# A change to a kernel

A Trainium2 kernel in raw Bass. Each change is traced through the code before it is run; then its result is given, and at the end why.

## The inputs

From the reference program:

~~~python
kernel_name = 'mk_hybrid_d1_jaxref_r8_6f90a3'
~~~

The reference program's inputs, by name, type and shape:

~~~text
L0_attn_a_x: float32 [4, 1024, 128]
L0_attn_a_w_attn: float32 [256, 128]
L0_attn_a_b_attn: float32 [256]
L0_attn_a_w_k2: float32 [128, 128]
L0_attn_a_b_k2: float32 [128]
L0_attn_a_w_proj: float32 [128, 128]
L0_attn_a_b_proj: float32 [128]
L0_attn_b_W_in: float32 [128, 512]
L0_attn_b_conv_w: float32 [256, 1, 4]
L0_attn_b_conv_b: float32 [256]
L0_attn_b_W_x: float32 [256, 96]
L0_attn_b_W_dt: float32 [64, 256]
L0_attn_b_b_dt: float32 [256]
L0_attn_b_A_log: float32 [256, 16]
L0_attn_b_D: float32 [256]
L0_attn_b_W_out: float32 [256, 128]
L0_ffn_sw1: float32 [128, 256]
L0_ffn_sw2: float32 [128, 256]
L0_ffn_sw3: float32 [256, 128]
L0_ffn_ew1: float32 [8, 128, 256]
L0_ffn_ew2: float32 [8, 128, 256]
L0_ffn_ew3: float32 [8, 256, 128]
L0_ffn_rw: float32 [128, 8]
L0_ffn_rb: float32 [8]
~~~

## The kernel

This version passes the check below. Parts that the changes do not touch are left out, as marked.

~~~python
from contextlib import ExitStack
import concourse.bass as bass
from concourse import mybir
ALU = mybir.AluOpType
ACT = mybir.ActivationFunctionType
AX = mybir.AxisListType
F32 = mybir.dt.float32
BF16 = mybir.dt.bfloat16
I32 = mybir.dt.int32
P = 128
B, T, D = 4, 1024, 128
N = B * T
HEADS, HD = 16, 8
GH = 4
GPB = HEADS // GH
GROUPS = B * GPB
BLK = T // P
PARTS = 3
COMBOS = PARTS * PARTS
KROWS = COMBOS * HD
# ... lines 21 to 24 left out
UNIT = 512
UPT = UNIT // P
ds = bass.ds
class Mem:
    def __init__(self, nc, ctx, stage):
        self.nc, self.ctx, self.stage, self.sems = nc, ctx, stage, []
    def sb(self, name, shape, dt=F32):
        return self.ctx.enter_context(self.nc.sbuf_tensor(f"{self.stage}_{name}", shape, dt))
    def ps(self, name, shape, dt=F32):
        return self.ctx.enter_context(self.nc.psum_tensor(f"{self.stage}_{name}", shape, dt))
    def sem(self, name):
        self.sems.append(self.ctx.enter_context(self.nc.semaphore(f"{self.stage}_{name}")))
        return self.sems[-1]
# ... lines 38 to 43 left out
    def pair(self, name):
        return [self.sem(f"{name}{k}") for k in range(2)]
class Turns:
    def __init__(self, eng, name, strides, room=4, first=0):
        self.eng = eng
        self.kept = {s: eng.alloc_register(f"{name}_turn_x{s}") for s in strides}
        self.scratch = [eng.alloc_register(f"{name}_value{n}") for n in range(room)]
        self.held = {}
        for s, r in self.kept.items():
            eng.reg_mov(r, s * first)
    def step(self):
        self.held = {}
        for s, r in self.kept.items():
            self.eng.reg_add(r, r, s)
    def at(self, stride, c):
        if c == 0:
            return self.kept[stride]
        if (stride, c) in self.held:
            return self.held[stride, c]
        if len(self.held) == len(self.scratch):
            r = self.held.pop(next(iter(self.held)))
        else:
            r = self.scratch[len(self.held)]
        self.held[stride, c] = r
        self.eng.reg_add(r, self.kept[stride], c)
        return r
class Linear:
    def __init__(self, turns, i, a=1, b=0):
        self.turns, self.i, self.a, self.b = turns, i, a, b
    def __mul__(self, n):
        return Linear(self.turns, self.i, self.a * n, self.b * n)
    def __add__(self, n):
        return Linear(self.turns, self.i, self.a, self.b + n)
    def __sub__(self, n):
        return self + -n
def now(v):
    return v.turns.at(v.a, v.b) if isinstance(v, Linear) else v
def constants(nc, m, dram):
    c = {}
    c["ident"] = m.sb("ident", [P, P])
# ... lines 84 to 86 left out
    c["strict"] = m.sb("strict", [P, GH, P])
    c["same_head"] = m.sb("same_head", [P, P])
    zrow = m.sb("zrow", [1, D])
    filled, made, zero_stored = m.sem("filled"), m.sem("made"), m.sem("zero_stored")
    with nc.Block() as block:
        @block.gpsimd
        def _(pool):
# ... lines 94 to 108 left out
            for d in range(HD):
                nc.gpsimd.affine_select(out=heads, in_=heads, compare_op=ALU.not_equal, fill=1.0, base=-GH * d,
                                        pattern=[[-GH * HD, GPB], [-1, GH], [0, HD]], channel_multiplier=1).then_inc(made, 1)
                pool.wait_ge(made, 6 + d)
        @block.sync
        def _(sp):
            sp.wait_ge(filled, 7)
            sp.dma_start(dram["xn"][N:N + 1, :], zrow[:]).then_inc(zero_stored, 16)
            sp.wait_ge(zero_stored, 16)
    return c
def project(nc, dram, c, a):
    with ExitStack() as ctx:
        m = Mem(nc, ctx, "proj")
        wrow = m.sb("wrow", [P, 3, P])
        wT = m.sb("wT", [P, 3, P])
        brow = m.sb("brow", [1, 3, P])
# ... lines 125 to 127 left out
        x = [m.sb(f"x{k}", [P, UPT, D]) for k in range(2)]
        stats = m.sb("stats", [P, UPT, 6])
        mv = [m.sb(f"mv{k}", [P, UPT, 2]) for k in range(2)]
        veps = m.sb("veps", [P, UPT])
        power = m.sb("power", [P, UPT])
        rstd = [m.sb(f"rstd{k}", [P, UPT]) for k in range(2)]
        xn = [m.sb(f"xn{k}", [P, UPT, D]) for k in range(2)]
# ... lines 135 to 142 stand in the diff
        w_loaded, w_turned, w_ready = m.sem("w_loaded"), m.sem("w_turned"), m.sem("w_ready")
        bias_ready, ones_ready = m.sem("bias_ready"), m.sem("ones_ready")
        veps_ready, passed = m.pair("veps"), m.sem("passed")
        x_loaded, stat, mean, rstd_ready, xn_ready = (m.pair(n) for n in ("x_loaded", "stat", "mean", "rstd", "xn_ready"))
        vp_ready, xT_made, xT_ready, mm_done = (m.pair(n) for n in ("vp_ready", "xT_made", "xT_ready", "mm_done"))
        q_ready, k_ready, ka_ready, qa_ready = (m.pair(n) for n in ("q_ready", "k_ready", "ka_ready", "qa_ready"))
        part1, rest1, part2, part3 = (m.pair(n) for n in ("part1", "rest1", "part2", "part3"))
        xn_stored, vp_stored, f_stored, parts_stored = (m.pair(n) for n in ("xn_st", "vp_st", "f_st", "parts_st"))
        def unit_of(t, i, k):
            at = ds(i * T + k * UNIT, UNIT) if not isinstance(i, int) else slice(i * T + k * UNIT, i * T + (k + 1) * UNIT)
# ... lines 153 to 155 left out
        with nc.Block() as block:
            @block.sync
            def _(sp):
                sp.dma_start(wrow[:, 0:2, :], a["w_attn"].rearrange("(j p) d -> p j d", p=P)).then_inc(w_loaded, 16)
                sp.dma_start(wrow[:, 2, :], a["w_k2"]).then_inc(w_loaded, 16)
                sp.dma_start(brow[:, 0:2, :], a["b_attn"].rearrange("(o j p) -> o j p", o=1, p=P)).then_inc(w_loaded, 16)
                sp.dma_start(brow[:, 2, :], a["b_k2"].rearrange("(o p) -> o p", o=1)).then_inc(w_loaded, 16)
                for k in range(2):
                    sp.dma_start(x[k][:], a["x"][k * UNIT:(k + 1) * UNIT, :].rearrange("(j p) d -> p j d", p=P)).then_inc(x_loaded[k], 16)
                def stores(i, k, more):
                    sp.wait_ge(xn_ready[k], i * UPT + UPT)
                    sp.dma_start(unit_of(dram["xn"], i, k), xn[k][:]).then_inc(xn_stored[k], 16)
                    if more:
                        sp.dma_start(x[k][:], unit_of(a["x"], i + 1, k)).then_inc(x_loaded[k], 16)
                    sp.wait_ge(vp_ready[k], i + 1)
                    sp.dma_start(unit_of(dram["vp"], i, k), vp[k][:].rearrange("p j h d -> p j (h d)")).then_inc(vp_stored[k], 16)
                def store_parts(i, k):
                    for s in range(PARTS):
                        sp.wait_ge((part1, part2, part3)[s][k], i + 1)
# ... lines 175 to 190 left out
            def _(dve):
                dve.wait_ge(w_loaded, 64)
                for j in range(3):
                    nc.vector.tensor_copy(bperm[:, j, :].rearrange("p (g d h) -> p g d h", g=GPB, h=GH),
                                          brow[:, j, :].rearrange("p (g h d) -> p g d h", g=GPB, h=GH)).then_inc(w_ready, 1)
                dve.wait_ge(w_turned, 1)
                nc.vector.tensor_copy(bias[:], psw[:, 3 * P:3 * P + 3]).then_inc(w_ready, 1)
                for j in range(3):
                    nc.vector.tensor_copy(wT[:, j, :].rearrange("p (g d h) -> p g d h", g=GPB, h=GH),
                                          psw[:, j * P:(j + 1) * P].rearrange("p (g h d) -> p g d h", g=GPB, h=GH)).then_inc(w_ready, 1)
                dve.wait_ge(w_ready, 7)
                nc.vector.tensor_scalar(sbias[:, 1:2], bias[:, 1:2], 1.0, None, ALU.mult).then_inc(bias_ready, 1)
                nc.vector.tensor_scalar(sbias[:, 0:1], bias[:, 0:1], SCALE, None, ALU.mult).then_inc(bias_ready, 1)
                nc.vector.tensor_scalar(sbias[:, 2:3], bias[:, 2:3], SCALE * 0.02, None, ALU.mult).then_inc(bias_ready, 1)
                def means(i, k):
                    dve.wait_ge(x_loaded[k], i * 16 + 16)
# ... lines 207 to 213 left out
                    dve.sem_inc(passed, 1)
                    for j in range(UPT):
                        nc.vector.bn_aggr(mv[k][:, j, :], stats[:, j, :]).then_inc(mean[k], 1)
                def normalise(i, k):
                    dve.wait_ge(rstd_ready[k], i + 1)
                    dve.wait_ge(xT_made[k], i)
                    dve.wait_ge(vp_ready[k], i)
                    dve.wait_ge(xn_stored[k], i * 16)
                    for j in range(UPT):
                        nc.vector.tensor_scalar(xn[k][:, j, :], x[k][:, j, :], mv[k][:, j, 0:1], rstd[k][:, j:j + 1],
                                                ALU.subtract, ALU.mult).then_inc(xn_ready[k], 1)
                def split_first(i, k):
# ... lines 226 to 239 stand in the diff
                with dve.Fori(0, B - 1) as i:
                    for k in range(2):
                        normalise(*ahead(i, k))
                        means(i + 1, k)
                        split_first(i, k)
                normalise(B - 1, 1)
                for k in range(2):
                    split_first(B - 1, k)
            @block.tensor
            def _(pe):
                pe.wait_ge(w_loaded, 64)
                for j in range(3):
                    turned = nc.tensor.transpose(psw[:, j * P:(j + 1) * P], wrow[:, j, :], c["ident"][:])
                pe.wait_ge(w_ready, 3)
                for j in range(3):
                    turned = nc.tensor.matmul(psw[:, 3 * P + j:3 * P + j + 1],
                                              bperm[:, j, :],
                                              c["ident"][0:1, 0:1], start=True, stop=True)
                turned.then_inc(w_turned, 1)
                pe.wait_ge(w_ready, 7)
                with pe.Fori(0, B) as i:
                    for k in range(2):
                        pe.wait_ge(xn_ready[k], i * UPT + UPT)
                        pe.wait_ge(xT_ready[k], i)
                        for j in range(UPT):
                            turned = nc.tensor.transpose(psx[k][:, j * P:(j + 1) * P], xn[k][:, j, :], c["ident"][:])
# ... lines 266 to 269 left out
                        pe.wait_ge(ka_ready[1 - k], i + k)
# ... lines 271 to 342 left out
STACKS = 4
RING = 4
SROWS = KROWS + PARTS
def rows_of(u):
    ch, j = UNITS[u]
    at = max(j * P, ch * QW)
# ... lines 349 to 360 left out
    for half in range(2):
# ... lines 362 to 368 left out
ROWT = row_tiles()
# ... lines 370 to 375 left out
def slot_costs():
# ... lines 377 to 380 left out
    for s, (u, heads) in enumerate(STEPS):
        half = len(heads) // 2 * rows_of(u)[1]
# ... lines 383 to 387 left out
    total, at, out = sum(cost[q] for q in slots), 0, {}
    for q in slots:
        at += cost[q]
        done = sum(len(v) for v in out.values())
# ... lines 392 to 412 left out
RPP = len(ORDER)
# ... lines 414 to 425 left out
def nth(g, x):
    if not isinstance(g, int):
        return g * RPP + (FIRST - 1 + x + 1)
    before = sum(kept(p, q) for p in range(g) for q in range(RPP))
# ... lines 430 to 435 left out
def attention(nc, dram, c):
    with ExitStack() as ctx:
        m = Mem(nc, ctx, "attn")
        qs = [m.sb(f"qs{k}", [SROWS, GH, T], BF16) for k in range(STACKS)]
        ks = [m.sb(f"ks{k}", [SROWS, GH, T], BF16) for k in range(STACKS)]
# ... lines 441 to 455 left out
        filled, passed, ones_ready, ones_stored = (m.sem(n) for n in ("filled", "passed", "ones_ready", "ones_st"))
        q_loaded, k_loaded = ([m.sem(f"{n}{k}") for k in range(STACKS)] for n in ("q_ld", "k_ld"))
        v_loaded, v_wide = m.pair("v_ld"), m.sem("v_wide")
# ... lines 459 to 464 left out
        split = [dram["parts"][q * PARTS:(q + 1) * PARTS].rearrange("s b (g d h) t -> (b g) s d (h t)", g=GPB, h=GH) for q in range(2)]
        yar = dram["yar"].rearrange("g (c j p) n -> g c p j n", c=2, p=P)
        def load_stack(sp, g, k):
            for s in range(PARTS):
                at = s * PARTS * HD
                sp.dma_start(ks[k][at:at + PARTS * HD], split[1][g]).then_inc(k_loaded[k], 16)
                sp.dma_start(qs[k][at:at + PARTS * HD],
                             split[0][g, s].unsqueeze(0).broadcast_to([PARTS, HD, GH * T])).then_inc(q_loaded[k], 16)
# ... lines 473 to 479 left out
        def row_tile(k, n, loads, bank, free):
# ... lines 481 to 485 left out
            blk, half, heads, w = ROWT[n]
# ... lines 487 to 507 left out
                done = nc.tensor.transpose(ps_rows[bank][:, b * P:(b + 1) * P], o[ch][:, b * P:(b + 1) * P], c["ident"][:])
# ... lines 509 to 540 left out
        def max_tile(g, n, bank, nth_done):
# ... lines 542 to 544 left out
            blk, half, heads, w = ROWT[n]
# ... lines 546 to 634 left out
        def widen(pool, g, k, loads):
            pool.wait_ge(v_loaded[k % 2], now(loads * 16))
            if not isinstance(g, int) or g >= 2:
                pool.wait_ge(pv_done, now((g - 1) * UPG))
            pool.sem_inc(passed, 1)
            nc.gpsimd.tensor_copy(vw[k % 2][:, :, :, 0:HD + 1].rearrange("p j h n -> p (j h) n"),
                                  vc[k % 2][:].rearrange("p j (h n) -> p (j h) n", h=GH)).then_inc(v_wide, 1)
# ... lines 642 to 664 left out
        with nc.Block() as block:
# ... lines 666 to 731 left out
            def _(act):
                act_group(act, 0, 0, False)
                turns = Turns(act, "attn_act", ATTN_STRIDES)
                with act.Fori(0, rounds) as turn:
                    i = Linear(turns, turn)
                    for k in range(4):
                        act_group(act, i * 4 + (k + 1), (k + 1) % 4, True)
                    turns.step()
# ... lines 740 to 743 left out
            def _(pool):
                for k in range(2):
                    nc.gpsimd.memset(vw[k][:], 0.0).then_inc(filled, 1)
                pool.wait_ge(filled, 2)
                widen(pool, 0, 0, 1)
                pool_group(pool, 0, 0, True, 1)
                turns = Turns(pool, "attn_pool", ATTN_STRIDES)
                with pool.Fori(0, rounds) as turn:
                    i = Linear(turns, turn)
                    for k in range(4):
                        pool_group(pool, i * 4 + (k + 1), (k + 1) % 4, True, i * 2 + ((k + 2) // 2 + 1))
                    turns.step()
                for g in range(GROUPS - 3, GROUPS):
# ... lines 757 to 964 stand in the diff
TILES_IN = N // P
SUB = 2
ROWS = SUB * P
TILES_EX = TOP * N // ROWS + EXPERTS
REGION = N + ROWS
EW = 2 * HIDDEN + HC * D
IDLE = EXPERTS * REGION
FULL = TOP * N // ROWS
ROWS_EX = IDLE + (TILES_EX - FULL) * ROWS
PADS = EXPERTS + TILES_EX - FULL
XROW = D + 2
TOKEN, GATE = D, D + 1
PADROW = TOP * N
# ... lines 978 to 981 left out
def unit_no(i, k):
    return slice(i * 2 + k, i * 2 + k + 1) if isinstance(i, int) else ds(i * 2 + k, 1)
def past(s, n):
    return not isinstance(s, int) or s >= n
def ffn(nc, dram, c, a, stage, src, dst):
    with ExitStack() as ctx:
# ... lines 988 to 993 left out
        w_loaded = m.sem("w_ld")
# ... lines 995 to 999 left out
def route(nc, dram, c, a, stage, src, w, w_loaded, count, t):
    with ExitStack() as ctx:
# ... lines 1002 to 1004 left out
        ones, before = m.sb("ones", [P, P], BF16), m.sb("before", [P, P], BF16)
# ... lines 1006 to 1009 left out
        xn = [m.sb(f"xn{k}", [P, TOP, UPT, XROW]) for k in range(2)]
# ... lines 1011 to 1031 left out
        s_loaded, ready, passed, counted = m.sem("s_ld"), m.sem("ready"), m.sem("passed"), m.sem("counted")
        x_loaded, xr_loaded, xT_made, stored = m.pair("x_ld"), m.pair("xr_ld"), m.sem("xT_made"), m.pair("stored")
# ... lines 1034 to 1124 left out
                done = nc.tensor.transpose(ps_x[:, j * P:(j + 1) * P], xn[k][:, 0, j, 0:D], c["ident"][:])
# ... lines 1126 to 1217 left out
                nc.vector.tensor_copy(before[:], c["strict"][:, 0, :]).then_inc(ready, 1)
# ... lines 1219 to 1337 left out
def make_table(nc, dve, t, count, step_dve, tabled):
    tiles, tilesi, ends, starts, onesv = t["tiles"], t["tilesi"], t["ends"], t["starts"], t["onesv"]
    tile, enum, begun, over, mine, rows, idle = (t[n] for n in ("tile", "enum", "begun", "over", "mine", "rows", "idle"))
    eid, first, at_expert, firsti = t["eid"], t["first"], t["at_expert"], t["firsti"]
# ... lines 1342 to 1367 left out
def run_experts(nc, dram, c, stage, w, w_loaded, t, base, base_loaded):
    with ExitStack() as ctx:
# ... lines 1370 to 1380 left out
        step, passed = m.sem("step"), m.sem("passed")
# ... lines 1382 to 1465 left out
                            done = nc.tensor.transpose(ps_x[q % 2][:, j * P:(j + 1) * P], x[q][:, j, 0:D], c["ident"][:])
# ... lines 1467 to 1513 left out
        both = [m.sb(f"both{k}", [P, UNIT]) for k in range(2)]
        out = [m.sb(f"out{u}", [P, UNIT]) for u in range(units)]
        y_loaded = [m.sem(f"y_ld{u}") for u in range(units)]
        both_ready, out_ready, stored = m.sem("both"), m.sem("out"), m.sem("stored")
# ... lines 1518 to 1544 left out
def routing_scratch(nc, m, dram, stages):
    for name, shape, dt in (("ex", (ROWS_EX, XROW), F32), ("ey", (PADROW + PADS * ROWS, D), F32), ("base", (N, D), F32)):
        dram[name] = nc.dram_tensor(f"{name}_dram", shape, dt).ap()
# ... lines 1548 to 1551 left out
CH = INNER // P
# ... lines 1553 to 1559 left out
def scan(nc, dram, c, a, kept, dst):
    with ExitStack() as ctx:
        m = Mem(nc, ctx, "ssm")
        win, wconv = m.sb("win", [P, 2 * INNER]), m.sb("wconv", [P, TAPS, INNER])
        half = [m.sb(f"half{n}", [P, UPT, D]) for n in range(TOP)]
# ... lines 1565 to 1573 left out
        xn, xr = m.sb("xn", [P, UPT, D]), m.sb("xr", [P, UPT, D])
# ... lines 1575 to 1593 left out
        ps_y = [m.ps(f"ps_y{ch}", [P, UNIT]) for ch in range(CH)]
        w_loaded, w_ready, filled, passed, passed_sp, a_ready = (m.sem(n) for n in ("w_ld", "w_ready", "filled", "passed", "passed_sp", "a_ready"))
        x_loaded, stat, mean, veps_ready, rstd_ready, xn_ready = (m.pair(n) for n in ("x_ld", "stat", "mean", "veps", "rstd", "xn"))
# ... lines 1597 to 1602 left out
        dbx_done, scan_done, hc_done, y_done = (m.pair(n) for n in ("dbx", "scan", "hc", "y_done"))
# ... lines 1604 to 1615 left out
                done = nc.tensor.transpose(ps_m[:, j * P:(j + 1) * P], xn[:, j, :], c["ident"][:])
# ... lines 1617 to 1762 left out
                nc.tensor.matmul(ps_y[ch][:], c["ident"][:], hc[ch][r % 2][:], start=r == 0, stop=r == STATES - 1).then_inc(y_done[k], 1)
# ... lines 1764 to 1778 left out
        def core_dve(dve, i, k, n):
# ... lines 1780 to 1789 left out
            for ch in range(CH):
# ... lines 1791 to 1793 left out
                if k == 0:
                    state, start = h0[ch][:, n, :], 0.0
                else:
# ... lines 1797 to 1800 left out
                    state, start = h1[ch][:, n % 2, :], h0[ch][:, n, UNIT - 1:UNIT]
                nc.vector.tensor_tensor_scan(state, decay[ch][n % 2][:], ps_d[ch][:], start, ALU.mult, ALU.add).then_inc(scan_done[k], 1)
        def core_pool(pool, i, k, n):
            pool.wait_ge(c_kept[k], now(i * STATES + n + 1))
            for ch in range(CH):
# ... lines 1806 to 1810 left out
                state = h0[ch][:, n, :] if k == 0 else h1[ch][:, n % 2, :]
# ... lines 1812 to 1832 left out
        def add_x(dve, i, k):
            dve.wait_ge(o_done[k], now(i + 1))
            dve.wait_ge(xr_loaded[k], now(i * 16 + 16))
            dve.wait_ge(out_stored[1 - k], now((i + k) * 16))
            nc.vector.tensor_tensor(out[:].rearrange("p j d -> p (j d)"), ps_m[:], xr[:].rearrange("p j d -> p (j d)"), ALU.add).then_inc(out_ready[k], 1)
# ... lines 1838 to 1876 left out
        with nc.Block() as block:
# ... lines 1878 to 1978 left out
            def _(pool):
                nc.gpsimd.memset(power[:], -0.5).then_inc(filled, 1)
                nc.gpsimd.memset(pick[:], 0.0).then_inc(filled, 1)
                sum_pool(pool, 0, 0)
                pool.wait_ge(filled, 3)
                prepare_pool(pool, 0, 0, 1)
                for s in range(PARTS):
                    nc.gpsimd.affine_select(out=pick[:], in_=pick[:], compare_op=ALU.not_equal, fill=1.0, base=-BC * s,
                                            pattern=[[-1, BC], [0, P]], channel_multiplier=1).then_inc(filled, 1)
                    pool.wait_ge(filled, 4 + s)
                pool.sem_inc(filled, 1)
                pool_unit(pool, 0, 0, True)
                turns = Turns(pool, "ssm_pool", SCAN_STRIDES)
                with pool.Fori(0, last) as turn:
                    i = Linear(turns, turn)
                    pool_unit(pool, i, 1, True)
                    pool_unit(pool, i + 1, 0, True)
                    turns.step()
                pool_unit(pool, last, 1, False)
        m.clear()
def build(nc, x, w_attn, b_attn, w_k2, b_k2, w_proj, b_proj, W_in, conv_w, conv_b, W_x, W_dt, b_dt, A_log, D_skip, W_out,
          sw1, sw2, sw3, ew1, ew2, ew3, rw, rb, y):
    rows = x.rearrange("b t d -> (b t) d")
# ... lines 2002 to 2008 stand in the diff
    with ExitStack() as ctx:
        m = Mem(nc, ctx, "const")
        c = constants(nc, m, dram)
        routing_scratch(nc, m, dram, ("ffn1", "ffn2"))
        project(nc, dram, c, {"x": rows, "w_attn": w_attn, "b_attn": b_attn, "w_k2": w_k2, "b_k2": b_k2})
        attention(nc, dram, c)
        memory(nc, dram, c, {"x": rows, "w_proj": w_proj, "b_proj": b_proj})
        ffn(nc, dram, c, experts, "ffn1", dram["x1"], None)
        scan(nc, dram, c, {"W_in": W_in, "conv_w": conv_w, "conv_b": conv_b, "W_x": W_x, "W_dt": W_dt, "b_dt": b_dt,
                           "A_log": A_log, "D": D_skip, "W_out": W_out}, x2, x3)
# ... lines 2019 to 2041 left out
~~~

## The check

Each version is built for the chip and then run in the instruction-level simulator with its race detector on. The run must end, and the outputs must be finite and agree with the reference within bounds. A version can fail by a data race, a semaphore race, a deadlock, NaN or inf, wrong values, a read of memory that it has not written, or a refusal by the build. The simulator fills memory that was never written with NaN and refuses most reads of bytes that still belong to an earlier tile.

## Change 1, to the kernel above

~~~diff
--- before.py
+++ after.py
@@ -135,8 +135,8 @@
         vp = [m.sb(f"vp{k}", [P, UPT, HEADS, HD + 1]) for k in range(2)]
         xnT = [m.sb(f"xnT{k}", [P, UNIT]) for k in range(2)]
         f = [m.sb(f"f{k}", [P, 4, UNIT]) for k in range(2)]
-        r = [m.sb(f"r{k}", [P, 4, UNIT]) for k in range(2)]
-        parts = [m.sb(f"parts{k}", [P, 4, PARTS, UNIT], BF16) for k in range(2)]
+        r = [m.sb(f"r{k}", [P, 2, UNIT]) for k in range(2)]
+        parts = [m.sb(f"parts{k}", [P, 2, PARTS, UNIT], BF16) for k in range(2)]
         psw = m.ps("psw", [P, UNIT])
         psx = [m.ps(f"psx{k}", [P, UNIT]) for k in range(2)]
         psq = [m.ps(f"psq{j}", [P, UNIT]) for j in range(3)]
@@ -226,14 +226,12 @@
                     dve.wait_ge(q_ready[k], i + 1)
                     nc.vector.scalar_tensor_tensor(f[k][:, 2, :], f[k][:, 0, :], 0.02, f[k][:, 0, :],
                                                    ALU.mult, ALU.min).then_inc(qa_ready[k], 1)
-                    dve.wait_ge(qa_ready[k], i + 1)
                     dve.wait_ge(k_ready[k], i + 1)
-                    dve.wait_ge(ka_ready[k], i + 1)
                     dve.wait_ge(parts_stored[k], i * 16)
-                    nc.vector.tensor_copy(parts[k][:, :, 0, :], f[k][:]).then_inc(part1[k], 1)
+                    nc.vector.tensor_copy(parts[k][:, :, 0, :], f[k][:, 0:2, :]).then_inc(part1[k], 1)
                     dve.wait_ge(part1[k], i + 1)
                     dve.wait_ge(part3[k], i)
-                    nc.vector.tensor_tensor(r[k][:], f[k][:], parts[k][:, :, 0, :], ALU.subtract).then_inc(rest1[k], 1)
+                    nc.vector.tensor_tensor(r[k][:], f[k][:, 0:2, :], parts[k][:, :, 0, :], ALU.subtract).then_inc(rest1[k], 1)
                 for k in range(2):
                     means(0, k)
                 normalise(0, 0)
@@ -757,208 +755,241 @@
                     pool_group(pool, g, g % 4, g + 1 < GROUPS, (g + 1) // 2 + 1)
         m.clear()
 HALF = BLK // 2
-MEM_STRIDES = sorted({1, 2, 7, 8, 16, 32, 64, 2 * PARTS * 16, 2 * PARTS * 16})
+RTILES = 4
+AM_RING = 2
+BLOCKS = B * BLK
+HALVES = B * 2
 def memory(nc, dram, c, a):
     with ExitStack() as ctx:
         m = Mem(nc, ctx, "mem")
-        wrow, wT, wpad = m.sb("wrow", [P, P]), m.sb("wT", [P, P]), m.sb("wpad", [P, GPB, P])
+        wrow, wT = m.sb("wrow", [P, P]), m.sb("wT", [P, P])
         brow, bias2 = m.sb("brow", [P, P]), m.sb("bias2", [P, P])
-        qs = [m.sb(f"qs{k}", [KROWS, GH, T], BF16) for k in range(2)]
-        ks = [m.sb(f"ks{k}", [KROWS, GH, T], BF16) for k in range(2)]
-        yt, vs, e = m.sb("yt", [P, BLK, D]), m.sb("vs", [P, BLK, D]), m.sb("e", [P, BLK, D])
-        kaT, qaT, ka = m.sb("kaT", [P, T]), m.sb("qaT", [P, T]), m.sb("ka", [P, BLK, P])
-        yT = m.sb("yT", [P, T])
-        x, xb, x1 = m.sb("x", [P, BLK, D]), m.sb("xb", [P, BLK, D]), m.sb("x1", [P, BLK, D])
-        state = m.sb("state", [P, BLK, HEADS, 32])
-        am = [m.sb(f"am{s}", [P, GH, P]) for s in range(2)]
-        ymT = m.sb("ymT", [P, GPB, T])
-        ps_t, ps_state, ps_p = m.ps("ps_t", [P, T]), m.ps("ps_state", [P, P]), m.ps("ps_p", [P, HALF, P])
-        ps_a = [m.ps(f"ps_a{s}", [P, GH, P]) for s in range(2)]
-        ps_y = [m.ps(f"ps_y{s}", [P, HALF, P]) for s in range(2)]
-        w_loaded, w_turned, w_ready, w_spread, filled = (m.sem(n) for n in ("w_ld", "w_turned", "w_ready", "w_spread", "filled"))
-        bias_ready = m.sem("bias_ready")
-        y_loaded, v_loaded, ka_loaded, qa_loaded, x_loaded = (m.sem(n) for n in ("y_ld", "v_ld", "ka_ld", "qa_ld", "x_ld"))
-        qs_loaded, ks_loaded = m.pair("qs_ld"), m.pair("ks_ld")
-        e_ready, ka_turned, ka_ready, y_turned, yT_ready = (m.sem(n) for n in ("e_ready", "ka_turned", "ka_ready", "y_turned", "yT_ready"))
-        state_done, state_ready = m.sem("state_done"), m.sem("state_ready")
-        a_done, a_ready, y_done, ym_ready = (m.sem(n) for n in ("a_done", "a_ready", "y_done", "ym_ready"))
-        p_done, xb_ready, x1_ready, x1_stored, passed = (m.sem(n) for n in ("p_done", "xb_ready", "x1_ready", "x1_st", "passed"))
-        split = [dram["parts"][q * PARTS:(q + 1) * PARTS].rearrange("s b (g d h) t -> (b g) s d (h t)", g=GPB, h=GH) for q in (2, 3)]
+        qr = [m.sb(f"qr{k}", [P, GH, T]) for k in range(2)]
+        kr = [m.sb(f"kr{k}", [P, GH, T]) for k in range(2)]
+        kaT, qaT = ([m.sb(f"{n}{k}", [P, T]) for k in range(2)] for n in ("kaT", "qaT"))
+        yt, vs, e = ([m.sb(f"{n}{k}", [P, BLK, D]) for k in range(2)] for n in ("yt", "vs", "e"))
+        ew = [m.sb(f"ew{k}", [P, BLK, HEADS, 32]) for k in range(2)]
+        ka = [m.sb(f"ka{k}", [P, HALF, P]) for k in range(3)]
+        x, xb = ([m.sb(f"{n}{k}", [P, BLK, D]) for k in range(2)] for n in ("x", "xb"))
+        x1 = [m.sb(f"x1{k}", [P, HALF, D]) for k in range(2)]
+        state = [m.sb(f"state{k}", [P, P]) for k in range(2)]
+        am = [m.sb(f"am{s}", [P, RTILES, GPB, P]) for s in range(AM_RING)]
+        ysT = [m.sb(f"ysT{k}", [P, HALF, P]) for k in range(2)]
+        ps_a = [m.ps(f"ps_a{r}", [P, GPB, P]) for r in range(RTILES)]
+        ps_y = [m.ps(f"ps_y{k}", [P, HALF, P]) for k in range(2)]
+        ps_p = m.ps("ps_p", [P, HALF, P])
+        ps_s = m.ps("ps_s", [P, UNIT])
+        w_loaded, w_turned, w_ready, bias_ready = (m.sem(n) for n in ("w_ld", "w_turned", "w_ready", "bias_ready"))
+        r_loaded, y_loaded, v_loaded, ka_loaded, qa_loaded, x_loaded = (m.pair(n) for n in ("r_ld", "y_ld", "v_ld", "ka_ld", "qa_ld", "x_ld"))
+        blank, e_ready, ew_ready, ka_turned, ka_ready = (m.sem(n) for n in ("blank", "e_ready", "ew_ready", "ka_turned", "ka_ready"))
+        state_done, state_ready, a_done, a_ready, y_done = (m.sem(n) for n in ("state_done", "state_ready", "a_done", "a_ready", "y_done"))
+        ys_ready, p_done, xb_ready, x1_ready, x1_stored, passed, passed_sp = (m.sem(n) for n in ("ys_ready", "p_done", "xb_ready", "x1_ready", "x1_st", "passed", "passed_sp"))
+        feature = [dram["fT"][q].rearrange("(g d r) (b t) -> b r d g t", g=GPB, d=HD, b=B) for q in range(2)]
         yar = dram["yar"].rearrange("(b g) (j p) n -> b g p j n", b=B, p=P)
-        def load_stack(sp, i, hg):
-            k = hg % 2
-            sp.wait_ge(a_done, i * 32 + (hg - 1) * 8 if hg >= 2 else i * 32)
-            for s in range(PARTS):
-                at = s * PARTS * HD
-                sp.dma_start(qs[k][at:at + PARTS * HD],
-                             split[0][i * GPB + hg, s].unsqueeze(0).broadcast_to([PARTS, HD, GH * T])).then_inc(qs_loaded[k], 16)
-                sp.dma_start(ks[k][at:at + PARTS * HD], split[1][i * GPB + hg]).then_inc(ks_loaded[k], 16)
-        def products(i, hg, b):
-            t, k = hg * BLK + b, hg % 2
+        def load_batch(sp, i):
+            k = i % 2
+            if i >= 2:
+                sp.wait_ge(a_done, (i - 1) * BLK)
+            for r in range(RTILES):
+                sp.dma_start(kr[k][32 * r:32 * r + HD], feature[1][i, r]).then_inc(r_loaded[k], 16)
+                sp.dma_start(qr[k][32 * r:32 * r + HD], feature[0][i, r]).then_inc(r_loaded[k], 16)
+            if i >= 2:
+                sp.wait_ge(ka_turned, (i - 1) * 2)
+            sp.dma_start(kaT[k][:], dram["fT"][1, :, i * T:(i + 1) * T]).then_inc(ka_loaded[k], 16)
+            if i >= 2:
+                sp.wait_ge(y_done, (i - 1) * BLK)
+                sp.wait_ge(e_ready, i - 1)
+                sp.sem_inc(passed_sp, 1)
+            for g in range(GPB):
+                sp.dma_start(yt[k][:, :, g * GH * HD:(g + 1) * GH * HD], yar[i, g]).then_inc(y_loaded[k], 16)
+            sp.dma_start(vs[k][:], dram["xn"][i * T + 1:(i + 1) * T + 1, :].rearrange("(j p) d -> p j d", p=P)).then_inc(v_loaded[k], 16)
+            sp.dma_start(qaT[k][:], dram["fT"][0, :, i * T:(i + 1) * T]).then_inc(qa_loaded[k], 16)
+            if i >= 2:
+                sp.wait_ge(xb_ready, i - 1)
+            sp.dma_start(x[k][:], a["x"][i * T:(i + 1) * T, :].rearrange("(j p) d -> p j d", p=P)).then_inc(x_loaded[k], 16)
+        def products(t):
+            i, b = t // BLK, t % BLK
+            k = i % 2
             if b == 0:
-                nc.tensor.wait_ge(qs_loaded[k], now(i * (2 * PARTS * 16) + (hg // 2 + 1) * PARTS * 16))
-                nc.tensor.wait_ge(ks_loaded[k], now(i * (2 * PARTS * 16) + (hg // 2 + 1) * PARTS * 16))
-            nc.tensor.wait_ge(a_ready, now(i * 32 + t - 1) if t else now(i * 32))
-            for h in range(GH):
-                done = nc.tensor.matmul(ps_a[t % 2][:, h, :], ks[k][:, h, b * P:(b + 1) * P], qs[k][:, h, b * P:(b + 1) * P],
-                                        start=True, stop=True)
+                nc.tensor.wait_ge(r_loaded[k], (i // 2 + 1) * 2 * RTILES * 16)
+            nc.tensor.wait_ge(a_ready, t * RTILES)
+            for g in range(GPB):
+                for r in range(RTILES):
+                    at = slice(32 * r, 32 * r + HD)
+                    done = nc.tensor.matmul(ps_a[r][:, g, :], kr[k][at, g, b * P:(b + 1) * P], qr[k][at, g, b * P:(b + 1) * P],
+                                            start=True, stop=True)
             done.then_inc(a_done, 1)
-        def outputs(i, hg, b):
-            t, half = hg * BLK + b, b // HALF
-            out = ps_y[half][:, b % HALF, :]
-            if b % HALF == 0:
-                if hg:
-                    nc.tensor.wait_ge(ym_ready, now(i * 8 + hg * 2 - 1 + half))
-                else:
-                    nc.tensor.wait_ge(ym_ready, now(i * 8))
-            if hg == 0 and b:
-                nc.tensor.wait_ge(state_ready, now(i * 7 + b))
-            nc.tensor.matmul(out, state[:, b, hg * GH:(hg + 1) * GH, :].rearrange("p h n -> p (h n)"), qaT[:, b * P:(b + 1) * P],
-                             start=True, stop=False)
-            nc.tensor.wait_ge(a_ready, now(i * 32 + t + 1))
-            for h in range(GH):
-                at = (hg * GH + h) * HD
-                done = nc.tensor.matmul(out[32 * h:32 * h + HD], e[:, b, at:at + HD], am[t % 2][:, h, :], start=False, stop=True)
+        def outputs(t):
+            i, b, half = t // BLK, t % BLK, t // HALF
+            k = i % 2
+            out = ps_y[half % 2][:, b % HALF, :]
+            if b == 0:
+                nc.tensor.wait_ge(y_loaded[k], (i // 2 + 1) * GPB * 16)
+                nc.tensor.wait_ge(qa_loaded[k], (i // 2 + 1) * 16)
+            if b % HALF == 0 and half >= 2:
+                nc.tensor.wait_ge(ys_ready, half - 1)
+            nc.tensor.matmul(out, yt[k][:, b, :], c["ident"][:], start=True, stop=False, skip_group_check=True)
+            if b:
+                nc.tensor.wait_ge(state_ready, i * (BLK - 1) + b)
+                nc.tensor.matmul(out, state[b % 2][:], qaT[k][:, b * P:(b + 1) * P], start=False, stop=False, skip_group_check=True)
+            else:
+                nc.tensor.wait_ge(ew_ready, (i + 1) * GH)
+            for r in range(RTILES):
+                nc.tensor.wait_ge(a_ready, t * RTILES + r + 1)
+                for g in range(GPB):
+                    done = nc.tensor.matmul(out[32 * g:32 * g + 32], ew[k][:, b, g * GH + r, :], am[t % AM_RING][:, r, g, :],
+                                            start=False, stop=r == RTILES - 1, skip_group_check=True)
             done.then_inc(y_done, 1)
-        def add_state(i, b):
+        def turn_ka(half):
+            if half % 2 == 0:
+                nc.tensor.wait_ge(ka_loaded[half // 2 % 2], (half // 4 + 1) * 16)
+            if half:
+                nc.tensor.wait_ge(ka_ready, half)
+            else:
+                nc.tensor.wait_ge(w_ready, 1)
+            if half >= 3:
+                nc.tensor.wait_ge(x1_ready, half - 2)
+            for b in range(HALF):
+                at = (half % 2 * HALF + b) * P
+                done = nc.tensor.transpose(ps_p[:, b, :], kaT[half // 2 % 2][:, at:at + P], c["ident"][:])
+            done.then_inc(ka_turned, 1)
+        def add_state(t):
+            i, b = t // BLK, t % BLK
+            nc.tensor.wait_ge(ka_ready, t // HALF + 1)
             if b == 0:
-                nc.tensor.wait_ge(e_ready, now(i * 1 + 1))
-                nc.tensor.wait_ge(ka_ready, now(i * 1 + 1))
-            nc.tensor.wait_ge(state_ready, now(i * 7 + b))
-            nc.tensor.matmul(ps_state[:], ka[:, b, :], e[:, b, :], start=b == 0, stop=True,
-                             skip_group_check=b > 0).then_inc(state_done, 1)
+                nc.tensor.wait_ge(e_ready, i + 1)
+            nc.tensor.wait_ge(state_ready, i * (BLK - 1) + b)
+            nc.tensor.matmul(ps_s[:, 0:P], ka[t // HALF % 3][:, b % HALF, :], e[i % 2][:, b, :], start=b == 0, stop=True,
+                             skip_group_check=True).then_inc(state_done, 1)
+        def project_half(half):
+            nc.tensor.wait_ge(ys_ready, half + 1)
+            nc.tensor.wait_ge(ka_ready, min(half + 2, HALVES))
+            nc.tensor.wait_ge(x1_ready, half)
+            for b in range(HALF):
+                done = nc.tensor.matmul(ps_p[:, b, :], ysT[half % 2][:, b, :], wT[:], start=True, stop=True)
+            done.then_inc(p_done, 1)
+        def make_e(dve, i):
+            k, n = i % 2, i // 2
+            dve.wait_ge(v_loaded[k], n * 16 + 16)
+            dve.wait_ge(y_loaded[k], (n + 1) * GPB * 16)
+            if i >= 2:
+                dve.wait_ge(state_done, (i - 1) * (BLK - 1))
+                dve.wait_ge(ew_ready, (i - 1) * GH)
+            nc.vector.tensor_tensor(e[k][:], vs[k][:], yt[k][:], ALU.subtract).then_inc(e_ready, 1)
+        def mask_products(dve, t):
+            dve.wait_ge(a_done, t + 1)
+            if t >= AM_RING:
+                dve.wait_ge(y_done, t - AM_RING + 1)
+            for r in range(RTILES):
+                nc.vector.tensor_tensor(am[t % AM_RING][:, r], ps_a[r][:], c["strict"][:], ALU.mult).then_inc(a_ready, 1)
+        def mask_state(dve, t):
+            i, b = t // BLK, t % BLK
+            dve.wait_ge(state_done, i * (BLK - 1) + b + 1)
+            if t:
+                dve.wait_ge(y_done, t)
+            nc.vector.tensor_tensor(state[(b + 1) % 2][:], ps_s[:, 0:P], c["same_head"][:], ALU.mult).then_inc(state_ready, 1)
+        def add_x(dve, half):
+            i = half // 2
+            dve.wait_ge(p_done, half + 1)
+            dve.wait_ge(xb_ready, i + 1)
+            if half >= 2:
+                dve.wait_ge(x1_stored, (half - 1) * 16)
+            at = half % 2 * HALF
+            nc.vector.tensor_tensor(x1[half % 2][:], ps_p[:], xb[i % 2][:, at:at + HALF, :], ALU.add).then_inc(x1_ready, 1)
         with nc.Block() as block:
             @block.sync
             def _(sp):
                 sp.dma_start(wrow[:], a["w_proj"]).then_inc(w_loaded, 16)
                 sp.dma_start(brow[:], a["b_proj"].rearrange("(o n) -> o n", o=1).broadcast_to([P, P])).then_inc(w_loaded, 16)
-                with sp.Fori(0, B) as i:
-                    sp.wait_ge(ka_turned, i)
-                    sp.dma_start(kaT[:], dram["fT"][1, :, ds(i * T, T)]).then_inc(ka_loaded, 16)
-                    sp.wait_ge(e_ready, i)
-                    sp.sem_inc(passed, 1)
-                    sp.dma_start(vs[:], dram["xn"][ds(i * T + 1, T), :].rearrange("(j p) d -> p j d", p=P)).then_inc(v_loaded, 16)
-                    sp.wait_ge(y_turned, i)
-                    for g in range(GPB):
-                        sp.dma_start(yt[:, :, g * GH * HD:(g + 1) * GH * HD], yar[i, g]).then_inc(y_loaded, 16)
-                    sp.wait_ge(y_done, i * 32)
-                    sp.sem_inc(passed, 1)
-                    sp.dma_start(qaT[:], dram["fT"][0, :, ds(i * T, T)]).then_inc(qa_loaded, 16)
-                    load_stack(sp, i, 0)
-                    load_stack(sp, i, 1)
-                    sp.wait_ge(xb_ready, i)
-                    sp.dma_start(x[:], a["x"][ds(i * T, T), :].rearrange("(j p) d -> p j d", p=P)).then_inc(x_loaded, 16)
-                    load_stack(sp, i, 2)
-                    load_stack(sp, i, 3)
+                for i in range(B):
+                    load_batch(sp, i)
             @block.tensor
             def _(pe):
                 pe.wait_ge(w_loaded, 32)
-                nc.tensor.transpose(ps_t[:, 0:P], wrow[:], c["ident"][:]).then_inc(w_turned, 1)
-                pe.wait_ge(w_ready, 1)
-                pe.wait_ge(filled, 2)
-                turns = Turns(pe, "mem_pe", MEM_STRIDES)
-                with pe.Fori(0, B) as turn:
-                    i = Linear(turns, turn)
-                    pe.wait_ge(ka_loaded, now(i * 16 + 16))
-                    pe.wait_ge(yT_ready, now(i * 1))
-                    for b in range(BLK):
-                        done = nc.tensor.transpose(ps_t[:, b * P:(b + 1) * P], kaT[:, b * P:(b + 1) * P], c["ident"][:])
-                    done.then_inc(ka_turned, 1)
-                    pe.wait_ge(qa_loaded, now(i * 16 + 16))
-                    for t in range(GPB * BLK):
-                        products(i, t // BLK, t % BLK)
-                        if t < BLK - 1:
-                            add_state(i, t)
-                        if t == 0:
-                            pe.wait_ge(y_loaded, now(i * 64 + 64))
-                            for b in range(BLK):
-                                done = nc.tensor.transpose(ps_t[:, b * P:(b + 1) * P], yt[:, b, :], c["ident"][:])
-                            done.then_inc(y_turned, 1)
-                        if t:
-                            outputs(i, (t - 1) // BLK, (t - 1) % BLK)
-                    outputs(i, GPB - 1, BLK - 1)
-                    pe.wait_ge(yT_ready, now(i * 1 + 1))
-                    pe.wait_ge(w_spread, HEADS * 16)
-                    for half in range(2):
-                        pe.wait_ge(ym_ready, now(i * 8 + 7 + half))
-                        pe.wait_ge(x1_ready, now(i * 2 + half))
-                        for b in range(half * HALF, (half + 1) * HALF):
-                            out = ps_p[:, b % HALF, :]
-                            nc.tensor.matmul(out, yT[:, b * P:(b + 1) * P], wT[:], start=True, stop=False)
-                            for hg in range(GPB):
-                                done = nc.tensor.matmul(out, ymT[:, hg, b * P:(b + 1) * P], wpad[:, hg, :], start=False, stop=hg == GPB - 1)
-                        done.then_inc(p_done, 1)
-                    turns.step()
+                nc.tensor.transpose(ps_p[:, 0, :], wrow[:], c["ident"][:]).then_inc(w_turned, 1)
+                products(0)
+                turn_ka(0)
+                for t in range(BLOCKS):
+                    if t + 1 < BLOCKS:
+                        products(t + 1)
+                    outputs(t)
+                    if t % BLK < BLK - 1:
+                        add_state(t)
+                    if t % HALF == 1 and t // HALF + 1 < HALVES:
+                        turn_ka(t // HALF + 1)
+                    if t % HALF == 2 and t >= HALF:
+                        project_half(t // HALF - 1)
+                project_half(HALVES - 1)
             @block.vector
             def _(dve):
-                nc.vector.memset(wpad[:], 0.0).then_inc(filled, 1)
-                nc.vector.memset(state[:], 0.0).then_inc(filled, 1)
-                dve.wait_ge(w_turned, 1)
-                nc.vector.tensor_copy(wT[:], ps_t[:, 0:P]).then_inc(w_ready, 1)
-                dve.wait_ge(w_loaded, 32)
-                nc.vector.tensor_scalar(bias2[:], brow[:], 2.0, None, ALU.mult).then_inc(bias_ready, 1)
-                dve.wait_ge(filled, 2)
-                turns = Turns(dve, "mem_dve", MEM_STRIDES)
-                with dve.Fori(0, B) as turn:
-                    i = Linear(turns, turn)
-                    dve.wait_ge(v_loaded, now(i * 16 + 16))
-                    dve.wait_ge(y_loaded, now(i * 64 + 64))
-                    dve.wait_ge(y_done, now(i * 32))
-                    nc.vector.tensor_tensor(e[:], vs[:], yt[:], ALU.subtract).then_inc(e_ready, 1)
-                    for t in range(GPB * BLK):
-                        dve.wait_ge(a_done, now(i * 32 + t + 1))
-                        if t >= 2:
-                            dve.wait_ge(y_done, now(i * 32 + t - 1))
-                        nc.vector.tensor_tensor(am[t % 2][:], ps_a[t % 2][:], c["strict"][:], ALU.mult).then_inc(a_ready, 1)
-                        if t < BLK - 1:
-                            dve.wait_ge(state_done, now(i * 7 + t + 1))
-                            nc.vector.tensor_tensor(state[:, t + 1, :, 0:HD], ps_state[:].rearrange("p (h d) -> p h d", d=HD),
-                                                    c["same_head"][:].rearrange("p (h d) -> p h d", d=HD), ALU.mult).then_inc(state_ready, 1)
-                    for half in range(2):
-                        dve.wait_ge(p_done, now(i * 2 + half + 1))
-                        dve.wait_ge(xb_ready, now(i * 1 + 1))
-                        dve.wait_ge(x1_stored, now(i * 32 + half * 16))
-                        nc.vector.tensor_tensor(x1[:, half * HALF:(half + 1) * HALF, :], ps_p[:], xb[:, half * HALF:(half + 1) * HALF, :],
-                                                ALU.add).then_inc(x1_ready, 1)
-                    turns.step()
+                mask_products(dve, 0)
+                make_e(dve, 0)
+                for t in range(BLOCKS):
+                    if t + 1 < BLOCKS:
+                        mask_products(dve, t + 1)
+                    if t % BLK < BLK - 1:
+                        mask_state(dve, t)
+                    if t % HALF == 2 and t >= HALF:
+                        add_x(dve, t // HALF - 1)
+                    if t % BLK == 3 and t // BLK + 1 < B:
+                        make_e(dve, t // BLK + 1)
+                add_x(dve, HALVES - 1)
             @block.scalar
             def _(act):
-                def batch(i, turn):
-                    act.wait_ge(ka_turned, now(i * 1 + 1))
-                    act.wait_ge(state_done, now(i * 7))
-                    nc.scalar.activation(ka[:].rearrange("p j n -> p (j n)"), ps_t[:], ACT.Copy).then_inc(ka_ready, 1)
-                    act.wait_ge(y_turned, now(i * 1 + 1))
-                    act.wait_ge(p_done, now(i * 2))
-                    nc.scalar.activation(yT[:], ps_t[:], ACT.Copy).then_inc(yT_ready, 1)
-                    if isinstance(i, int):
-                        act.wait_ge(w_ready, 1)
-                        act.wait_ge(filled, 2)
-                        for h in range(HEADS):
-                            at = 32 * (h % GH)
-                            act.dma_start(wpad[at:at + HD, h // GH, :], wT[h * HD:(h + 1) * HD, :]).then_inc(w_spread, 16)
-                    for hg in range(GPB):
-                        for half in range(2):
-                            act.wait_ge(y_done, now(i * 32 + (hg * BLK + (half + 1) * HALF)))
-                            nc.scalar.activation(ymT[:, hg, half * HALF * P:(half + 1) * HALF * P],
-                                                 ps_y[half][:].rearrange("p j n -> p (j n)"), ACT.Copy).then_inc(ym_ready, 1)
-                    for half in range(2):
-                        at = turn * T + half * HALF * P
-                        act.wait_ge(x1_ready, now(i * 2 + (half + 1)))
-                        act.dma_start(dram["x1"][slice(at, at + HALF * P) if isinstance(at, int) else ds(at, HALF * P), :].rearrange("(j p) d -> p j d", p=P),
-                                      x1[:, half * HALF:(half + 1) * HALF, :]).then_inc(x1_stored, 16)
-                batch(0, 0)
-                turns = Turns(act, "mem_act", MEM_STRIDES, first=1)
-                with act.Fori(1, B) as turn:
-                    batch(Linear(turns, turn), turn)
-                    turns.step()
-                act.wait_ge(x1_stored, B * 32)
+                def keep_ka(half):
+                    act.wait_ge(ka_turned, half + 1)
+                    if half >= 3:
+                        before = half - 2
+                        act.wait_ge(state_done, before // 2 * (BLK - 1) + (HALF if before % 2 else 0))
+                    nc.scalar.activation(ka[half % 3][:], ps_p[:], ACT.Copy).then_inc(ka_ready, 1)
+                def keep_y(half):
+                    act.wait_ge(y_done, (half + 1) * HALF)
+                    if half >= 2:
+                        act.wait_ge(p_done, half - 1)
+                    nc.scalar.activation(ysT[half % 2][:], ps_y[half % 2][:], ACT.Copy).then_inc(ys_ready, 1)
+                def store_x1(half):
+                    act.wait_ge(x1_ready, half + 1)
+                    act.dma_start(dram["x1"][half * HALF * P:(half + 1) * HALF * P, :].rearrange("(j p) d -> p j d", p=P),
+                                  x1[half % 2][:]).then_inc(x1_stored, 16)
+                act.wait_ge(w_turned, 1)
+                nc.scalar.activation(wT[:], ps_p[:, 0, :], ACT.Copy).then_inc(w_ready, 1)
+                keep_ka(0)
+                for half in range(HALVES):
+                    if half + 1 < HALVES:
+                        keep_ka(half + 1)
+                    if half >= 1:
+                        store_x1(half - 1)
+                    keep_y(half)
+                store_x1(HALVES - 1)
+                act.wait_ge(x1_stored, HALVES * 16)
             @block.gpsimd
             def _(pool):
+                def widen(i):
+                    k = i % 2
+                    pool.wait_ge(e_ready, i + 1)
+                    if i >= 2:
+                        pool.wait_ge(y_done, (i - 1) * BLK)
+                    pool.sem_inc(passed, 1)
+                    for r in range(GH):
+                        nc.gpsimd.tensor_copy(ew[k][:].rearrange("p j (g h) n -> p j g h n", h=GH)[:, :, :, r, r * HD:(r + 1) * HD],
+                                              e[k][:].rearrange("p j (g h d) -> p j g h d", g=GPB, h=GH)[:, :, :, r, :]).then_inc(ew_ready, 1)
+                def add_bias(i):
+                    pool.wait_ge(x_loaded[i % 2], i // 2 * 16 + 16)
+                    if i >= 2:
+                        pool.wait_ge(x1_ready, (i - 1) * 2)
+                    pool.sem_inc(passed, 1)
+                    nc.gpsimd.tensor_tensor(xb[i % 2][:], x[i % 2][:], bias2[:].unsqueeze(1).broadcast_to([P, BLK, P]), ALU.add).then_inc(xb_ready, 1)
+                for k in range(2):
+                    nc.gpsimd.memset(ew[k][:], 0.0).then_inc(blank, 1)
+                pool.wait_ge(blank, 2)
+                widen(0)
+                pool.wait_ge(w_loaded, 32)
+                nc.gpsimd.tensor_scalar(bias2[:], brow[:], 2.0, 1.0, ALU.mult, ALU.mult).then_inc(bias_ready, 1)
                 pool.wait_ge(bias_ready, 1)
-                with pool.Fori(0, B) as i:
-                    pool.wait_ge(x_loaded, i * 16 + 16)
-                    pool.wait_ge(x1_ready, i * 2)
-                    nc.gpsimd.tensor_tensor(xb[:], x[:], bias2[:].unsqueeze(1).broadcast_to([P, BLK, P]), ALU.add).then_inc(xb_ready, 1)
+                add_bias(0)
+                for i in range(1, B):
+                    widen(i)
+                    add_bias(i)
         m.clear()
 EXPERTS, HIDDEN, TOP = 8, 256, 2
 HC = HIDDEN // P
@@ -2002,7 +2033,7 @@
     def scratch(name, shape, dt=F32):
         return nc.dram_tensor(name, shape, dt).ap()
     dram = {"xn": scratch("xn_dram", (N + 1, D)), "vp": scratch("vp_dram", (N, HEADS * (HD + 1))),
-            "fT": scratch("fT_dram", (2, P, N)), "parts": scratch("parts_dram", (4 * PARTS, B, P, T), BF16),
+            "fT": scratch("fT_dram", (2, P, N)), "parts": scratch("parts_dram", (2 * PARTS, B, P, T), BF16),
             "yar": scratch("yar_dram", (16, T, 32)), "x1": scratch("x1_dram", (N, D))}
     x2, x3 = scratch("x2_dram", (N, D)), scratch("x3_dram", (N, D))
     experts = {"sw1": sw1, "sw2": sw2, "sw3": sw3, "ew1": ew1, "ew2": ew2, "ew3": ew3, "rw": rw, "rb": rb}
~~~

### Trace

1. Hunks in order.
 - `project` buffers: `r` and `parts` go from 4 to 2 planes.
 - `split_first`: the DVE waits on `qa_ready` and `ka_ready` go; the copy and the subtract read `f[k][:, 0:2, :]`.
 - `memory` is rewritten. Python loops run over 32 blocks and 8 halves, with features loaded at partitions 32r, double buffers, and PSUM tiles `ps_a` x4, `ps_y` x2, `ps_p`, `ps_s`. Widening moves to Pool, `ka` gets three slots, and all semaphores are new.
 - `build`: DRAM `parts` goes from 12 to 6 planes.

2. `project`: does dropping `ka_ready` expose a read? The copy and subtract now read only planes 0 and 1, covered by `q_ready` and `k_ready`; plane 2 is written by DVE from plane 0. The attention loader reads `dram["parts"][q * PARTS:(q + 1) * PARTS]` for q in 0 and 1, which is 6 planes and agrees with the new size. The stores, and the ACT waits before the next write of `f`, lie in left-out lines and cannot be judged.

3. Space. PSUM: 4 + 2 + 1 + 1 = 8 banks, each tile 512 fp32, which fits exactly. SBUF per partition:
 - `qr`+`kr` 65536, `kaT`+`qaT` 16384, `yt`/`vs`/`e` 24576, `ew` 32768
 - `ka` 6144, `x`/`xb` 16384, `x1` 4096, `state` 1024
 - `am` 16384, `ysT` 4096, weights and biases 2048

 The sum is 189440 bytes, about 185 KiB. Constants visible add about 3.5 KiB, against about 208 KiB usable. There is room unless the left-out constants are large.

4. Values and legality of the products. `feature[1][i, r]` is [d=8, g=4, t=1024] and lands in `kr[k][32r:32r+8]`; only those rows are read. Row tile r writes only `ps_a[r]`, so no two row tiles share a bank. In `outputs`, head g*4+r sits in `ew` at columns r*8..r*8+7, so it lands on PSUM rows 32g+8r+d, which is the (h d) order of `yt`. The first matmul of each block has `start=True` over 128 partitions; the Trainium skill's PSUM page says this clears bits across the whole bank but not data. Blocks finished earlier in the bank keep their values, and none receives another add. The sums are right.

5. Rings. `am[t % 2]`: `mask_products(t)` waits `y_done >= t - 1`, so outputs(t-2) are finished. `state[(b + 1) % 2]`: `mask_state(t)` waits `y_done >= t`, so outputs(t-1), the slot's last reader, are finished. `ps_s`: `add_state` waits `state_ready >= i*7 + b`, hence the preceding mask. `ka` slot for half 3 waits `state_done >= 4`, exactly half 0's four readers; half 4 waits 7. These close.

6. Loads for i = 2. `kr`/`qr` wait `a_done >= 8`, `kaT` waits `ka_turned >= 2`, `yt` waits `y_done >= 8` and `e_ready >= 1`, `x` waits `xb_ready >= 1`. Each is the last reader of batch 0. `make_e(2)` waits `state_done >= 7` and `ew_ready >= 4`, so both readers of `e[0]` are done. Pool's `widen(2)` waits `y_done >= 8`.

7. Is there a cycle? At PE t=6, `project_half(0)` needs `ys_ready >= 1`. ACT's order is keep_ka(0), keep_ka(1), keep_y(0), keep_ka(2), store_x1(0), keep_y(1), so keep_y(0) needs only `y_done >= 4`. DVE `add_x(0)` at t=6 follows mask_products(7), whose products PE issues at the start of t=6. At t=9 `turn_ka(3)` waits `x1_ready >= 1`, met by that add_x. No circular wait appears.

8. `ps_p` is one bank shared by transposes and projections. PE's order comes from `t % HALF == 1` and `t % HALF == 2`:
 - t=1: turn_ka(1)
 - t=5: turn_ka(2)
 - t=6: project_half(0)
 - t=9: turn_ka(3)
 - t=10: project_half(1)

 Does project_half(0) wait until ACT has copied out turn_ka(2)? That copy is keep_ka(2), `nc.scalar.activation(ka[half % 3][:], ps_p[:], ACT.Copy)`, which raises `ka_ready` to 3. The wait is `nc.tensor.wait_ge(ka_ready, min(half + 2, HALVES))`, which for half 0 is 2. Value 2 is reached by keep_ka(1), whose transposes PE issued at t=1.

9. Could another wait supply the order? Between turn_ka(2) and project_half(0), PE runs products(7), outputs(6) and add_state(6).
 - products(7) waits `a_ready >= 28`, from DVE.
 - outputs(6) waits `state_ready >= 6` and `a_ready` up to 28, from DVE.
 - add_state(6) waits `ka_ready >= 2`, `e_ready` and `state_ready >= 6`.
 - project_half(0) adds `ys_ready >= 1`, raised by keep_y(0), which ACT issues before keep_ka(2), and `x1_ready >= 0`.

 DVE's masks wait only on `a_done`, `y_done` and `state_done`, which come from PE. None follows keep_ka(2). PE may therefore write `ps_p` while ACT reads it, or before it reads. The middle trip is alike: project_half(3) at t=18 follows turn_ka(5) at t=17, needs 6 and waits 5. Only halves 6 and 7, where the count reaches 8, are covered.

10. One further place: `add_x(2)` waits `x1_stored >= 16`, while store_x1(1) may already be in flight on the same semaphore as store_x1(0). Increments of 1 per engine from both could make up the 16; the DMA page warns of this. It comes at t=14, after the `ps_p` overlap at t=6.

11. Weighing. The unordered PE write against the ACT read of `ps_p` exists on every schedule as a missing order, first at project_half(0), and is also a same-bank conflict. The possible semaphore mix on `x1_stored` comes later. A schedule in which PE overtakes ACT would also spoil `ka`, but the detector should speak first. The forecast is a data race on `ps_p`.

Verdict before the run: it fails with a data race (chance of passing: 6 in 100).

### Result

The version failed with a data race.

~~~text
PsumBankConflict: PSUM bank conflict (core 0): PE WRITE(mem_ps_p) and the earlier Activation READ(mem_ps_p) both use PSUM bank 6, partitions 0-31, and nothing orders them: the earlier instruction is Activation instruction #413 and engine PE is only synchronized with Activation instructions through #412.
Prior Instruction I-7389 : ACT Activation wait:S[mem_ka_turned]>=3 out=[dt.float32@mem_ka2_set:[[512, 128], [1, 512]]] in=[dt.float32@mem_ps_p_set:[[512, 128], [1, 512]], 0, 1, 0] func=ActivationFunctionType.Copy  update:S[mem_ka_ready]++1
Current Instruction I-5911 :  PE Matmult wait:S[mem_x1_ready]>=0 out=[dt.float32@mem_ps_p_set:[[512, 128], [1, 128]]] in=[dt.float32@mem_wT_set:[[128, 128], [1, 128]], dt.float32@mem_ysT0_set:[[512, 128], [1, 128]]] start_tensor_calc=True stop_tensor_calc=True tile_size=(128, 128) tile_position=(0, 0) 
~~~

## Trying a fix

Step 8 found it: PE's write to `mem_ps_p` is project_half(0), Activation #413 is keep_ka(2), waiting `mem_ka_turned` >= 3, and PE knows Activation only through #412. The count must cover turn_ka(half + 2). Step 10's early count on `x1_stored` is mended too.

~~~diff
--- before.py
+++ after.py
@@ -864,5 +864,5 @@
         def project_half(half):
             nc.tensor.wait_ge(ys_ready, half + 1)
-            nc.tensor.wait_ge(ka_ready, min(half + 2, HALVES))
+            nc.tensor.wait_ge(ka_ready, min(half + 3, HALVES))
             nc.tensor.wait_ge(x1_ready, half)
             for b in range(HALF):
@@ -894,5 +894,5 @@
             dve.wait_ge(xb_ready, i + 1)
             if half >= 2:
-                dve.wait_ge(x1_stored, (half - 1) * 16)
+                dve.wait_ge(x1_stored, half * 16)
             at = half % 2 * HALF
             nc.vector.tensor_tensor(x1[half % 2][:], ps_p[:], xb[i % 2][:, at:at + HALF, :], ALU.add).then_inc(x1_ready, 1)
~~~

Before project_half(h) PE has issued turn_ka(h + 2), so h + 3 copies, capped at 8, cover every transpose; ACT reaches keep_ka(h + 2) without needing that projection. add_x(h) now waits for all h stores issued so far, and the next store follows its `x1_ready`. ACT issues store_x1(h - 1) before needing add_x(h), so no cycle appears. No space is added. The remaining risk is a later fault in `memory` that the early stop hid. Chance of passing: 85 in 100.

The patched version passed the check.

The run confirms that the build accepts the patched counts and that the check reports no fault; the patched version was not run on a chip. The `ka_ready` edit cures the missing order without surplus. The `x1_stored` edit was not tested alone and gives up the overlap of `add_x(h)` with the store of half h - 1. The forecast's wait for "all h stores" holds only from h = 2, under `if half >= 2:`.

## Why change 1 failed

The Trainium skill's PSUM page gives the rule: two engines that touch one bank and quadrant need an order, even when neither of them writes. On a chip, by that page, such an overlap raises `PSUM_COLLISION` and corrupts reads, so a run can give wrong values (not run). Before the change the transposes used `ps_t` and the projections `ps_p`, so the two uses shared no tile.

The trace in hindsight. The forecast was right, and by the real cause; steps 8 and 9 decided it. One detail of step 9 is false: `add_state(6)` does not wait on `e_ready`, because that wait stands under `if b == 0:` and b is 6 there. Step 1 also overstates that all semaphores are new: `w_loaded`, `a_done`, `x1_stored` and others are declared as single semaphores before and after the diff. The argument rests on neither detail.

The passing run settles that the build accepted the space and that no further fault was reported, also from the stores and ACT waits on unprinted lines that step 2 left open.

Step 10's suspicion follows from the printed code, though no message reported it. The increments of `store_x1(1)` are ordered neither after the wait of `add_x(2)` for 16 nor after the increments of `store_x1(0)`, so 16 did not prove that half 0 had been stored. In the patched version `add_x(2)` waits for 32, which counts both stores, and the third store comes after that wait.

To carry over. When a rewrite lets two uses share one PSUM bank, list the writer's issue order and check that before each write some wait, direct or through another engine, covers the last reader of the preceding write and not only the reader before it.
